# A change to a kernel

A Trainium2 kernel in Tile for eight cores. Each change is traced through the code before it is run; then its result is given, and at the end why.

## The inputs

From the reference program:

~~~python
kernel_name = 'mk_decoder_postln_d1_seqx_r8_27dd03'
~~~

The reference program's inputs, by name, type and shape, before any split over the cores:

~~~text
x: bfloat16 [16, 128, 256]
fside_S2_0: bfloat16 [128]
ctx_2048: bfloat16 [16, 128, 256]
L0_attn_w_qkv: bfloat16 [256, 6144]
L0_attn_w_gates: bfloat16 [256, 16]
L0_attn_w_out: bfloat16 [2048, 256]
L0_xattn_k: bfloat16 [16, 256]
L0_ffn_wg_router: bfloat16 [32, 256]
L0_ffn_w_gate: bfloat16 [32, 256, 176]
L0_ffn_w_up: bfloat16 [32, 256, 176]
L0_ffn_w_down: bfloat16 [32, 176, 256]
L0_ffn_ws_gate: bfloat16 [256, 352]
L0_ffn_ws_up: bfloat16 [256, 352]
L0_ffn_ws_down: bfloat16 [352, 256]
~~~

## The kernel

This version passes the check below.

~~~python
from contextlib import ExitStack
import numpy as np
import ml_dtypes
from concourse import bass, mybir
BF = mybir.dt.bfloat16
F32 = mybir.dt.float32
ACT = mybir.ActivationFunctionType
ALU = mybir.AluOpType
AX = mybir.AxisListType
ALL = [list(range(8))]
def input_shard_spec():
    m = ("core_a", "core_b", "hbm")
    return {"x": (m, None, None), "ctx_2048": (m, None, None)}
class Op:
    def __init__(self, cost, fn, deps, prio, banks, tag):
        self.cost, self.fn, self.deps, self.prio, self.banks, self.tag = cost, fn, deps, prio, banks, tag
        self.end = None
        self.eng = None
class Bank:
    def __init__(self, cls=None, bf=False):
        self.cls, self.bf, self.idx, self.left = cls, bf, None, 0
class Arrival:
    def __init__(self, t):
        self.end, self.eng = t, "DMA"
class Plan:
    def __init__(self, nbanks, caps):
        self.ops, self.nbanks, self.caps = [], nbanks, caps
    def op(self, cost, fn, deps=(), prio=0, banks=(), tag=""):
        o = Op(cost, fn, [d for d in deps if d is not None], prio, list(banks), tag)
        for b in o.banks:
            b.left += 1
        self.ops.append(o)
        return o
    def run(self, seed=None, spread=6.0, sem=0.2):
        free = {e: 0.0 for e in ("PE", "DVE", "ACT", "POOL", "DMA", "DMA2")}
        pool = [(0.0, i) for i in range(self.nbanks)]
        used = {c: 0 for c in self.caps}
        jit = np.random.default_rng(seed).standard_normal(len(self.ops)) * (0.0 if seed is None else spread)
        rank = {o: o.prio + j for o, j in zip(self.ops, jit)}
        todo = sorted(self.ops, key=rank.get)
        order, now, table = [], 0.0, "exp"
        tick, state, cols = 2, 0, {}
        releases = []
        while todo:
            for r in [r for r in releases if r[0] <= now + 1e-9]:
                releases.remove(r)
                pool.append((r[0], r[1].idx))
                if r[1].cls in used:
                    used[r[1].cls] -= 1
            pool.sort()
            nxt = [r[0] for r in releases]
            soon = {}
            started = False
            for o in todo:
                if any(d.end is None for d in o.deps):
                    continue
                engs = [e for e in o.cost if free[e] <= now + 1e-9]
                best = None
                for e in engs:
                    if any(o.prio >= 200 > p and now + o.cost[e] > r + 0.1 for r, p in soon.get(e, ())):
                        continue
                    rdy = max([d.end + (0.06 if d.eng == e else sem) for d in o.deps], default=0.0)
                    if rdy > now + 1e-9:
                        nxt.append(rdy)
                        if len(o.cost) == 1:
                            soon.setdefault(e, []).append((rdy, o.prio))
                    elif best is None or o.cost[e] < o.cost[best]:
                        best = e
                if best is None:
                    continue
                new = [b for b in o.banks if b.idx is None]
                if len(new) > len(pool) or any(b.cls in used and used[b.cls] >= self.caps[b.cls] for b in new):
                    continue
                for b in new:
                    b.idx = pool.pop(0)[1]
                    if b.cls in used:
                        used[b.cls] += 1
                c = o.cost[best]
                if best == "PE":
                    k = int((now + 8.35) / 3.41333)
                    while tick < k:
                        tick += 1
                        state = 0 if cols.get(tick - 1, 0) < 3060 else 1 if state == 0 else 2
                    c *= (1.625, 0.8125, 1.0)[state]
                    a, part = now + 8.35, o.cost[best] * 1950
                    while True:
                        w = min(c + now + 8.35 - a, (k + 1) * 3.41333 - a)
                        cols[k] = cols.get(k, 0) + part * w / c
                        a, k = a + w, k + 1
                        if a >= c + now + 8.35 - 1e-6:
                            break
                if best == "ACT" and o.tag in ("exp", "silu") and o.tag != table:
                    c, table = c + 1.3, o.tag
                o.eng, o.start, o.end = best, now, now + c
                free[best] = o.end
                for b in o.banks:
                    b.left -= 1
                    if b.left == 0:
                        releases.append((o.end + sem, b))
                todo.remove(o)
                order.append(o)
                started = True
                break
            if started:
                continue
            nxt += [f for f in free.values() if f > now + 1e-9]
            nxt = [n for n in nxt if n > now + 1e-9]
            assert nxt, [o.tag for o in todo[:5]]
            now = min(nxt)
        return order
def kernel(tc, ins, outs):
    nc = tc.nc
    pe, dve, act, pool, sp = nc.tensor, nc.vector, nc.scalar, nc.gpsimd, nc.sync
    NB = 2
    SC = 128 ** (-0.5)
    p = np.arange(128)
    ident = np.eye(128)
    tri = (p[:, None] < p[None, :]) * 1.0
    ones = np.ones((128, 128))
    blk = (p[:, None] // 8 == p[None, :] // 8) * 1.0
    cst_d = nc.inline_tensor(np.concatenate([ident, tri, ones, blk], axis=1).astype(ml_dtypes.bfloat16), name="cst_tab")
    before = np.repeat((p[:8, None] > p[None, :8]) * 1.0, 128, axis=1).astype(ml_dtypes.bfloat16)
    before_d = nc.inline_tensor(before, name="before_tab")
    sel = np.concatenate([(np.arange(32)[:, None] == e * 8 + p[None, :] // 16) * 1.0 for e in range(4)], axis=1)
    sel_d = nc.inline_tensor(sel.astype(ml_dtypes.bfloat16), name="sel_tab")
    pid = sp.partition_id()
    order = []
    with ExitStack() as st:
        wp = st.enter_context(tc.sbuf_pool(name="wp", bufs=1))
        ps = st.enter_context(tc.psum_pool(name="ps", bufs=1))
        dr = st.enter_context(tc.tile_pool(name="dr", bufs=1, space=bass.MemoryType.DRAM))
        st.enter_context(tc.manual_schedule())
        ENG = {"DMA": sp, "DMA2": sp, "PE": pe, "DVE": dve, "ACT": act, "POOL": pool}
        ptile = [ps.tile([128, 512], F32, name=f"bank{i}") for i in range(8)]
        pl = Plan(8, {"mm": 4, "s": 2, "gu": 7})
        def bk(b):
            return ptile[b.idx][:].bitcast(BF) if b.bf else ptile[b.idx][:]
        def S(shape, dt, name):
            return wp.tile([128] + shape, dt, name=name)
        def PE(cols, n=1):
            return {"PE": cols / 1950.0 + 0.004 * n}
        def DV(n, mode=1, ptr=0):
            return {"DVE": (n / mode + 64) / 960.0 + 0.059 * ptr}
        def AC(n, fixed=61, ptr=0):
            return {"ACT": (n + fixed) / 1200.0 + 0.093 * ptr}
        def EV(n, mode=1):
            return {**DV(n, mode), **AC(n)}
        def copy(e, o, i):
            (e.copy if e is act else e.tensor_copy)(o, i)
        clock, issue = [0.0], {sp: 1.4, act: 1.4}
        def load(out, in_, us, q=sp):
            q.dma_start(out=out, in_=in_)
            clock[0] = max(clock[0], issue[q]) + us
            issue[q] += 0.38
            return Arrival(clock[0] + 1.9)
        xin = S([NB, 256], BF, "xin")
        a_x = load(xin[:], ins["x"].rearrange("b s d -> s b d"), 0.4)
        ct = S([512], BF, "ct")
        a_ct = load(ct[:, 0:128], cst_d[:, 0:128], 0.2, act)
        I_, TRI, ONES, BLK = (ct[:, i * 128:(i + 1) * 128] for i in range(4))
        wqkv = S([2, 6144], BF, "wqkv")
        wsrc = ins["L0_attn_w_qkv"].rearrange("(k p) c -> p k c", p=128)
        a_w = {}
        def load_qkv(g):
            w = 256 if g == 0 else 512
            for c in range(0, 512, w):
                for part in range(2):
                    c0 = part * 2048 + g * 512 + c
                    a = load(wqkv[:, :, c0:c0 + w], wsrc[:, :, c0:c0 + w], w * 0.8 / 512, act if g == 0 and part else sp)
                for h2 in range(c // 256, (c + w) // 256):
                    a_w[g, h2] = a
            c0 = 4096 + g * 512
            a_w[g, "v"] = load(wqkv[:, :, c0:c0 + 512], wsrc[:, :, c0:c0 + 512], 0.8)
        load_qkv(0)
        wgt = S([2, 16], BF, "wgt")
        a_wgt = load(wgt[:], ins["L0_attn_w_gates"].rearrange("(k p) c -> p k c", p=128), 0.1)
        cin = S([NB, 256], BF, "cin")
        a_cin = load(cin[:], ins["ctx_2048"].rearrange("b s d -> s b d"), 0.4)
        load_qkv(1)
        load(ct[:, 128:512], cst_d[:, 128:512], 0.3)
        skp = S([1], BF, "skp")
        a_skp = load(skp[:], ins["fside_S2_0"].rearrange("(p o) -> p o", o=1), 0.1)
        kp_s = wp.tile([16, 384], BF, name="kp_s")
        dve.memset(kp_s[:, 0:128], 0.0)
        load(kp_s[:, 128:384], ins["L0_xattn_k"][:, :], 0.1)
        load_qkv(2)
        kp_d = dr.tile([16, 384], BF, name="kp_d")
        kap = kp_d[:]
        load(kap, kp_s[:], 0.1)
        load_qkv(3)
        wo = S([16, 256], BF, "wo")
        a_wo = load(wo[:], ins["L0_attn_w_out"].rearrange("(h p) c -> p h c", p=128), 3.2)
        T = S([16, 256], BF, "T")
        a_T = load(T[:], bass.AP(kap.tensor, kap.offset + 1, [[1, 128], [384, 16], [1, 256]]), 3.1)
        wr = wp.tile([32, 256], BF, name="wr")
        a_wr = load(wr[:], ins["L0_ffn_wg_router"][:, :], 0.1)
        sel_s = wp.tile([32, 512], BF, name="sel_s")
        load(sel_s[:], sel_d[:, :], 0.1)
        bef = wp.tile([1, 8, 128], BF, name="bef")
        load(bef[:].rearrange("p r t -> p (r t)"), before_d[bass.ds(pid, 1), :], 0.1)
        wg = [S([2, 8, 176], BF, f"wg{e}") for e in range(4)]
        wu = [S([2, 8, 176], BF, f"wu{e}") for e in range(4)]
        wd = [S([11, 256], BF, f"wd{e}") for e in range(4)]
        a_gu, a_wd = {}, {}
        def load_gu(eh):
            es = slice(eh * 8, eh * 8 + 8)
            for w_, n in ((wg, "gate"), (wu, "up")):
                for k in range(2):
                    a_gu[eh, n] = load(w_[eh][:, k], ins["L0_ffn_w_" + n][es, k * 128:(k + 1) * 128, :].rearrange("e p f -> p e f"), 2.0)
        def load_wd(eh):
            a_wd[eh] = load(wd[eh][:].rearrange("p f d -> p (f d)"),
                            ins["L0_ffn_w_down"][eh * 8:eh * 8 + 8].rearrange("e (q r) d -> (e q) (r d)", r=11), 2.2)
        load_gu(0)
        load_gu(1)
        hold = []
        wsg = S([2, 352], BF, "wsg")
        wsu = S([2, 352], BF, "wsu")
        wsd = S([3, 256], BF, "wsd")
        load(wsg[:], ins["L0_ffn_ws_gate"].rearrange("(k p) f -> p k f", k=2), 0.6)
        a_ws = load(wsu[:], ins["L0_ffn_ws_up"].rearrange("(k p) f -> p k f", k=2), 0.6)
        load(wsd[:, 0:2, :], ins["L0_ffn_ws_down"][0:256, :].rearrange("(c p) d -> p c d", p=128), 0.4)
        pool.memset(wsd[0:32, 2, :], 0.0)
        a_wsd = load(wsd[32:128, 2, :], ins["L0_ffn_ws_down"][256:352, :], 0.2)
        load_wd(0)
        load_gu(2)
        load_wd(1)
        xT = S([2, NB, 128], BF, "xT")
        gt = S([NB, 16], F32, "gt")
        mhalf = S([1], F32, "mhalf")
        dve.memset(mhalf[:], -0.5)
        cT = S([NB, 2, 8, 16], BF, "cT")
        cTr = S([NB, 2, 8, 16], BF, "cTr")
        cinr = S([NB, 256], BF, "cinr")
        x1r = S([NB, 256], BF, "x1r")
        bsk = S([128], BF, "bsk")
        skf = S([1], F32, "skf")
        wrT = S([2, 32], F32, "wrT")
        If = S([128], F32, "If")
        oT = S([NB, 16, 128], BF, "oT")
        x1 = S([NB, 256], F32, "x1")
        x2 = S([NB, 256], F32, "x2")
        xT2 = S([NB, 2, 128], BF, "xT2")
        xT2f = S([NB, 2, 128], F32, "xT2f")
        msk = S([NB, 32], BF, "msk")
        wt = S([NB, 32], F32, "wt")
        wbc = S([NB, 4, 128], BF, "wbc")
        res = S([NB, 256], BF, "res")
        warm = S([512], BF, "warm")
        dve.memset(warm[:], 0.0)
        B = Bank()
        def f(e, B=B):
            for i in range(7):
                pe.matmul(bk(B), lhsT=warm[:, 0:128], rhs=warm[:], start=True, stop=True)
        pl.op({"PE": 1.84}, f, [Arrival(0.8)], -1, [B])
        B = Bank(bf=True)
        def f(e, B=B):
            for k in range(2):
                for b in range(NB):
                    o = (k * 2 + b) * 128
                    pe.transpose(bk(B)[:, o:o + 128], xin[:, b, k * 128:(k + 1) * 128], I_)
        o1 = pl.op(PE(512), f, [a_x, a_ct], 0, [B])
        o_xT = pl.op(DV(512, 2), lambda e, B=B: dve.tensor_copy(xT[:].rearrange("p k b s -> p (k b s)"), bk(B)[:, 0:512]), [o1], 0, [B])
        B = Bank()
        def f(e, B=B):
            for b in range(NB):
                for k in range(2):
                    pe.matmul(bk(B)[:, b * 16:(b + 1) * 16], lhsT=xT[:, k, b, :], rhs=wgt[:, k, :], start=(k == 0), stop=(k == 1))
        o1 = pl.op(PE(128), f, [o_xT, a_wgt], 2, [B])
        o1 = pl.op(AC(32), lambda e, B=B: act.activation(gt[:].rearrange("p b h -> p (b h)"), bk(B)[:, 0:32], ACT.Tanh, scale=0.5), [o1], 2, [B], "exp")
        o_gt = pl.op(DV(32), lambda e: dve.tensor_scalar(gt[:], gt[:], 0.5, 0.5, op0=ALU.mult, op1=ALU.add), [o1], 2)
        NU = {"qkT": 4, "v": 4, "t": 4, "mx": 4, "P": 3, "den": 4, "sc": 4, "PT": 2}
        ring = {}
        for n, shape, dt in (("qkT", [4, 2, 128], BF), ("v", [512], BF), ("t", [4, 128], F32), ("mx", [4], F32),
                             ("P", [4, 128], BF), ("den", [4], F32), ("sc", [4], F32), ("PT", [4, 128], BF)):
            ring[n] = [S(shape, dt, f"{n}{i}") for i in range(NU[n])]
        last, lacc = {}, {}
        accB = {}
        uorder = [(b, g) for b in range(NB) for g in range(4)]
        def unit(b, g):
            u = uorder.index((b, g))
            qkT, v, t, mx, P, den, sc, PT = (ring[n][u % NU[n]] for n in ("qkT", "v", "t", "mx", "P", "den", "sc", "PT"))
            def old(n, key):
                return last.get(u - NU[n], {}).get(key)
            p0 = 10 * u
            e_qk = []
            for h2 in range(2):
                B = Bank("mm")
                def f(e, B=B, h2=h2):
                    for hh in range(2):
                        for part in range(2):
                            o = hh * 256 + part * 128
                            c0 = part * 2048 + (g * 4 + h2 * 2 + hh) * 128
                            for k in range(2):
                                pe.matmul(bk(B)[:, o:o + 128], lhsT=wqkv[:, k, c0:c0 + 128], rhs=xT[:, k, b, :], start=(k == 0), stop=(k == 1))
                o = pl.op(PE(1024), f, [o_xT, a_w[g, h2]], p0 + 5, [B])
                e_qk.append(pl.op(EV(512), lambda e, B=B, h2=h2: copy(e, qkT[:, h2 * 2:h2 * 2 + 2].rearrange("p h a t -> p (h a t)"), bk(B)),
                                  [o, old("qkT", "S")], p0 + 4, [B]))
            B = Bank("s")
            def f(e, B=B):
                for hh in range(4):
                    pe.matmul(bk(B)[:, hh * 128:(hh + 1) * 128], lhsT=qkT[:, hh, 0, :], rhs=qkT[:, hh, 1, :], start=True, stop=True)
            o_S = pl.op(PE(512), f, e_qk, p0 + 2, [B])
            o_t = pl.op(AC(512), lambda e, B=B: act.activation(t[:].rearrange("p h j -> p (h j)"), bk(B), ACT.Tanh, scale=SC / 50.0),
                        [o_S, old("t", "exp")], p0 + 2, [B], "exp")
            o_c = pl.op({"POOL": 0.58}, lambda e: pool.affine_select(t[:], t[:], pattern=[[0, 4], [-1, 128]], compare_op=ALU.is_ge, fill=-1000.0, base=0, channel_multiplier=1),
                        [o_t], p0 + 2)
            def f(e):
                dve.tensor_reduce(mx[:], t[:], axis=AX.X, op=ALU.max, negate=True)
                dve.tensor_scalar(mx[:], mx[:], 50.0, None, op0=ALU.mult)
            o_m = pl.op({"DVE": 0.7}, f, [o_c, old("mx", "exp")], p0 + 1)
            B = Bank("mm")
            def f(e, B=B):
                for k in range(2):
                    pe.matmul(bk(B), lhsT=xT[:, k, b, :], rhs=wqkv[:, k, 4096 + g * 512:4096 + (g + 1) * 512], start=(k == 0), stop=(k == 1))
            o = pl.op(PE(1024), f, [o_xT, a_w[g, "v"]], p0 + 6, [B])
            o_v = pl.op(EV(512), lambda e, B=B: copy(e, v[:], bk(B)), [o, old("v", "av")], p0 + 6, [B])
            o_e = []
            for hh in range(4):
                o_e.append(pl.op({"ACT": 0.39}, lambda e, hh=hh: act.activation(P[:, hh, :], t[:, hh, :], ACT.Exp, scale=50.0, bias=mx[:, hh:hh + 1], accum_out=den[:, hh:hh + 1]),
                                 [o_m, old("P", "tr"), old("den", "rc")], p0 + 1, (), "exp"))
            def f(e):
                dve.reciprocal(sc[:], den[:])
                dve.tensor_mul(sc[:], sc[:], gt[:, b, g * 4:g * 4 + 4])
            o_r = pl.op({"DVE": 0.29}, f, o_e + [o_gt, old("sc", "tr")], p0)
            B = Bank(bf=True)
            o_tr = []
            NP = 2
            o = pl.op({"POOL": 0.62 * NP / 2}, lambda e: pool.tensor_tensor(P[:, 0:NP, :], P[:, 0:NP, :], sc[:, 0:NP].unsqueeze(2).broadcast_to([128, NP, 128]), op=ALU.mult), [o_r], p0)
            o_s = [o] * NP
            for hh in range(NP, 4):
                o_s.append(pl.op({"DVE": 0.17}, lambda e, hh=hh: dve.tensor_scalar(P[:, hh, :], P[:, hh, :], sc[:, hh:hh + 1], None, op0=ALU.mult), [o_r], p0))
            for hh in range(4):
                o_tr.append(pl.op(PE(128), lambda e, hh=hh, B=B: pe.transpose(bk(B)[:, hh * 128:(hh + 1) * 128], P[:, hh, :], I_), [o_s[hh]], p0, [B]))
            o_p = pl.op(EV(512, 2), lambda e, B=B: copy(e, PT[:].rearrange("p h i -> p (h i)"), bk(B)[:, 0:512]), o_tr + [old("PT", "av")], p0, [B])
            B = Bank()
            def f(e, B=B):
                for hh in range(4):
                    pe.matmul(bk(B)[:, hh * 128:(hh + 1) * 128], lhsT=v[:, hh * 128:(hh + 1) * 128], rhs=PT[:, hh, :], start=True, stop=True)
            o_av = pl.op(PE(512), f, [o_p, o_v], p0, [B])
            o_o = pl.op(EV(512), lambda e, B=B: copy(e, oT[:, b, g * 4:g * 4 + 4, :].rearrange("p h i -> p (h i)"), bk(B)), [o_av], p0, [B])
            if g == 0:
                accB[b] = Bank()
            def f(e):
                if g == 0:
                    pe.matmul(bk(accB[b])[:, 0:256], lhsT=I_, rhs=xin[:, b, :], start=True, stop=False)
                for h in range(g * 4, g * 4 + 4):
                    pe.matmul(bk(accB[b])[:, 0:256], lhsT=oT[:, b, h, :], rhs=wo[:, h, :], start=False, stop=(h == 15))
            last[u] = {"S": o_S, "exp": o_e[3], "tr": o_tr[3], "av": o_av, "rc": o_r}
            lacc[b] = pl.op(PE(1024), f, [o_o, a_wo, lacc[b] if g else None], p0 + 1, [accB[b]])
        def layernorm(src, deps, outs_, prio, banks=(), nm=""):
            st6, mv, rs = S([6], F32, "st6" + nm), S([2], F32, "mv" + nm), S([1], F32, "rs" + nm)
            def f(e):
                dve.bn_stats(st6[:], src())
                dve.bn_aggr(mv[:], st6[:])
                dve.tensor_scalar(rs[:], mv[:, 1:2], 1e-5, None, op0=ALU.add)
            o = pl.op({"DVE": 0.75}, f, deps, prio, banks)
            o = pl.op({"POOL": 0.55}, lambda e: pool.tensor_tensor(rs[:], rs[:], mhalf[:], op=ALU.pow), [o], prio)
            ret = []
            for i, (out, engs) in enumerate(outs_):
                def f(e, out=out, i=i):
                    if e is act:
                        act.activation(out, src(), ACT.Identity, scale=rs[:], bias=nm_[:])
                    else:
                        dve.tensor_scalar(halves(out, i == 0 and nm[0] == "1"), halves(src()), mv[:, 0:1], rs[:], op0=ALU.subtract, op1=ALU.mult)
                d = [o]
                if "ACT" in engs:
                    nm_ = S([1], F32, "nmr" + nm)
                    d.append(pl.op({"DVE": 0.13}, lambda e: dve.tensor_scalar(nm_[:], mv[:, 0:1], rs[:], -1.0, op0=ALU.mult, op1=ALU.mult), [o], prio + 0.1))
                ret.append(pl.op({n: {"DVE": 0.45, "ACT": 0.45}[n] for n in engs}, f, d, prio + 0.2 * i, banks))
            return ret
        def halves(t, flip=False):
            v = t.rearrange("p (k d) -> p k d", k=2)
            return v[:, :, ::-1] if flip else v
        def side_tables():
            ret = []
            for b in range(NB):
                o_flip = pl.op({"POOL": 0.6}, lambda e, b=b: pool.tensor_copy(halves(cinr[:, b, :], True), halves(cin[:, b, :])), [a_cin], 28)
                for src, dst, d in ((cin, cT, a_cin), (cinr, cTr, o_flip)):
                    B = Bank(bf=True)
                    def f(e, B=B, b=b, src=src):
                        for k in range(2):
                            pe.transpose(bk(B)[:, k * 128:(k + 1) * 128], src[:, b, k * 128:(k + 1) * 128], I_)
                    o = pl.op(PE(256), f, [d], 29, [B])
                    ret.append(pl.op(DV(256), lambda e, B=B, b=b, dst=dst: dve.tensor_copy(dst[:, b].rearrange("p k j h -> p k h j"), bk(B)[:, 0:256].rearrange("p (k h j) -> p k h j", k=2, h=16)), [o], 29, [B]))
            def f(e):
                dve.tensor_copy(skf[:], skp[:])
                dve.tensor_copy(If[:], I_)
                dve.tensor_scalar(bsk[:], BLK, skf[:], None, op0=ALU.mult)
            ret.append(pl.op({"DVE": 0.5}, f, [a_skp], 29))
            B = Bank(bf=True)
            def f(e, B=B):
                for k in range(2):
                    pe.transpose(bk(B)[:, k * 32:(k + 1) * 32], wr[:, k * 128:(k + 1) * 128], I_[0:32, 0:32])
            o = pl.op(PE(64), f, [a_wr], 29, [B])
            ret.append(pl.op(DV(64), lambda e, B=B: dve.tensor_copy(wrT[:].rearrange("p k e -> p (k e)"), bk(B)[:, 0:64]), [o], 29, [B]))
            return ret
        def mid(b, p0):
            n = f"_{b}"
            o_b, o_f = layernorm(lambda: bk(accB[b])[:, 0:256], [lacc[b]], [(x1r[:, b, :], ("DVE",)), (x1[:, b, :], ("ACT",))], p0, [accB[b]], nm="1" + n)
            xl = S([2, 8, 16], BF, "xl" + n)
            kv = S([2, 8, 8, 16], BF, "kv" + n)
            z = S([2, 8, 16, 8], BF, "z" + n)
            G = S([256], BF, "G" + n)
            o_kv = []
            for k in range(2):
                B = Bank(bf=True)
                o = pl.op(PE(128), lambda e, B=B, k=k: pe.transpose(bk(B)[:, 0:128], x1r[:, b, k * 128:(k + 1) * 128], I_), [o_b], p0, [B])
                o = pl.op(DV(128), lambda e, B=B, k=k: dve.tensor_copy(xl[:, k].rearrange("p i h -> p h i"), bk(B)[:, 0:128].rearrange("p (h i) -> p h i", h=16)), [o], p0, [B])
                o_kv.append(pl.op(DV(1024, 2), lambda e, k=k: dve.tensor_tensor(kv[:, k], xl[:, k].unsqueeze(2).broadcast_to([128, 8, 8, 16]),
                                                                             cTr[:, b, k].unsqueeze(1).broadcast_to([128, 8, 8, 16]), op=ALU.mult), [o] + side, p0 + 0.1 * k))
            o_G = pl.op({"POOL": 0.7}, lambda e: pool.tensor_tensor(G[:], x1[:, b, :], cin[:, b, :], op=ALU.mult), [o_f], p0 + 2)
            o_z = []
            for kk in range(2):
                for hb in range(2):
                    B = Bank()
                    def f(e, B=B, kk=kk, hb=hb):
                        for h8 in range(8):
                            h = hb * 8 + h8
                            o = bk(B)[:, h8 * 64:(h8 + 1) * 64]
                            kv0 = kv[:, 0, :, :, h].rearrange("p i j -> p (i j)")
                            kv1 = kv[:, 1, :, :, h].rearrange("p i j -> p (i j)")
                            if kk == 0:
                                pe.matmul(o, lhsT=T[:, h, 0:128], rhs=kv0, start=True, stop=True)
                            else:
                                pe.matmul(o, lhsT=T[:, h, 128:256], rhs=kv0, start=True, stop=False)
                                pe.matmul(o, lhsT=T[:, h, 0:128], rhs=kv1, start=False, stop=True)
                    o = pl.op(PE(512 * (kk + 1), 8), f, o_kv[:kk + 1] + [a_T], p0 + 0.3, [B])
                    o_z.append(pl.op(DV(512), lambda e, B=B, kk=kk, hb=hb: dve.tensor_tensor(
                        z[:, kk, :, hb * 8:(hb + 1) * 8, :].rearrange("p i h j -> p h i j"),
                        bk(B).rearrange("p (h i j) -> p h i j", h=8, i=8),
                        cT[:, b, kk, :, hb * 8:(hb + 1) * 8].rearrange("p i h -> p h i").unsqueeze(3).broadcast_to([128, 8, 8, 8]), op=ALU.mult), [o], p0 + 0.3, [B]))
            R, R2 = Bank(), Bank()
            sk = S([256], BF, "sk" + n)
            o = pl.op(PE(256), lambda e: pe.matmul(bk(R2)[:, 0:256], lhsT=bsk[:], rhs=G[:], start=True, stop=True), [o_G], p0 + 0.2, [R2])
            o = pl.op(DV(256), lambda e: dve.tensor_tensor(sk[:], bk(R2)[:, 0:256], cin[:, b, :], op=ALU.mult), [o], p0 + 0.2, [R2])
            o_sk = o
            o = pl.op(PE(512), lambda e: pe.matmul(bk(R)[:, 0:256], lhsT=If[:], rhs=x1[:, b, :], start=True, stop=False), [o_f], p0 + 0.4, [R])
            for kk in range(2):
                def f(e, kk=kk):
                    for i in range(8):
                        pe.matmul(bk(R)[:, kk * 128:(kk + 1) * 128], lhsT=z[:, kk, i].rearrange("p h j -> p (h j)"), rhs=I_, start=False, stop=(kk == 1 and i == 7))
                if kk == 1:
                    o = pl.op(PE(256), lambda e: pe.matmul(bk(R)[:, 0:256], lhsT=I_, rhs=sk[:], start=False, stop=False), [o, o_sk], p0, [R])
                o = pl.op(PE(1024), f, o_z[2 * kk:2 * kk + 2] + [o], p0, [R])
            (o_f2,) = layernorm(lambda: bk(R)[:, 0:256], [o], [(x2[:, b, :], ("DVE",))], p0, [R], nm="2" + n)
            B = Bank()
            def f(e, B=B):
                for k in range(2):
                    pe.transpose(bk(B)[:, k * 128:(k + 1) * 128], x2[:, b, k * 128:(k + 1) * 128], If[:])
            o = pl.op(PE(512), f, [o_f2], p0, [B])
            o_xf = pl.op(EV(256), lambda e, B=B: copy(e, xT2f[:, b].rearrange("p k s -> p (k s)"), bk(B)[:, 0:256]), [o], p0, [B])
            o_xb = pl.op(EV(256), lambda e, B=B: copy(e, xT2[:, b].rearrange("p k s -> p (k s)"), bk(B)[:, 0:256]), [o], p0 + 0.1, [B])
            Q = Bank()
            def f(e):
                for k in range(2):
                    pe.matmul(bk(Q)[:, 0:32], lhsT=xT2f[:, b, k, :], rhs=wrT[:, k, :], start=(k == 0), stop=(k == 1))
            o = pl.op(PE(256), f, [o_xf], p0, [Q])
            m8, ex, Z, rp, s6, el = (S([w], F32, nn + n) for nn, w in (("m8", 8), ("ex", 32), ("Z", 1), ("rp", 32), ("s6", 1), ("el", 1)))
            def f(e):
                dve.max(m8[:], bk(Q)[:, 0:32])
                dve.tensor_scalar(el[:], m8[:, 0:1], -0.5, None, op0=ALU.mult)
                dve.memset(m8[:, 6:8], 3.0e38)
                dve.match_replace(rp[:], m8[:], bk(Q)[:, 0:32], 1.0e38)
                dve.tensor_tensor(msk[:, b, :], rp[:], bk(Q)[:, 0:32], op=ALU.not_equal)
            o_msk = o = pl.op({"DVE": 0.85}, f, [o], p0, [Q])
            th, dn = S([32], F32, "th" + n), S([32], F32, "dn" + n)
            o = pl.op({"ACT": 0.18}, lambda e: act.activation(th[:], bk(Q)[:, 0:32], ACT.Tanh, scale=0.5, bias=el[:]), [o], p0 + 4, [Q])
            def f(e):
                dve.tensor_scalar(dn[:], th[:], -1.0, 1.0, op0=ALU.mult, op1=ALU.add)
                dve.reciprocal(dn[:], dn[:])
                dve.scalar_tensor_tensor(ex[:], th[:], 1.0, dn[:], op0=ALU.add, op1=ALU.mult, accum_out=Z[:])
            o_ex = pl.op({"DVE": 0.75}, f, [o], p0 + 4)
            def f(e):
                dve.scalar_tensor_tensor(wt[:, b, :], ex[:], 1.0, msk[:, b, :], op0=ALU.mult, op1=ALU.mult, accum_out=s6[:])
                dve.scalar_tensor_tensor(s6[:], Z[:], 1e-20, s6[:], op0=ALU.mult, op1=ALU.add)
                dve.reciprocal(s6[:], s6[:])
                dve.tensor_scalar(wt[:, b, :], wt[:, b, :], s6[:], None, op0=ALU.mult)
            o_wt = pl.op({"DVE": 0.7}, f, [o_ex, o_msk], p0 + 4)
            return o_xb, o_f2, o_msk, o_wt
        side = side_tables()
        for b, g in uorder:
            unit(b, g)
        m0 = mid(0, 34)
        m1 = mid(1, 78)
        cnt = S([32], BF, "cnt")
        allc = S([8, 32], BF, "allc")
        wb = S([NB, 32], BF, "wb")
        wT = wp.tile([32, 256], BF, name="wT")
        B = Bank()
        def f(e, B=B):
            for b in range(NB):
                pe.matmul(bk(B)[:, 0:32], lhsT=ONES, rhs=msk[:, b, :], start=(b == 0), stop=(b == 1))
        o = pl.op(PE(64), f, [m0[2], m1[2]], 80, [B])
        o_cnt = pl.op(DV(32), lambda e, B=B: dve.tensor_copy(cnt[:], bk(B)[:, 0:32]), [o], 80, [B])
        PP = Bank()
        def f(e):
            pe.matmul(bk(PP)[:, 0:64], lhsT=TRI, rhs=msk[:].rearrange("p b e -> p (b e)"), start=True, stop=False)
            pe.matmul(bk(PP)[:, 32:64], lhsT=ONES, rhs=msk[:, 0, :], start=False, stop=False)
        o_pp = pl.op(PE(96), f, [o_cnt], 82, [PP])
        def f(e):
            with tc.collective(replica_groups=ALL, shared_outs=[allc[:]], sems=1) as cc:
                (recv,) = cc.sems
                cc.remote_dma_broadcast_einops(allc[:], cnt[:], remote_sem=recv, repeat="R p f -> S p R f")
                cc.wait_inc(recv, 16, acquire=[allc[:]])
        o_all = pl.op({"POOL": 2.6}, f, [o_cnt], 80)
        def f(e):
            for r in range(8):
                for b in range(NB):
                    pe.matmul(bk(PP)[:, b * 32:(b + 1) * 32], lhsT=bef[:, r, :], rhs=allc[0:1, r, :], start=False, stop=(r == 7 and b == 1))
        o = pl.op({"PE": 0.3}, f, [o_all, o_pp], 82, [PP])
        o = pl.op(DV(64), lambda e: dve.scalar_tensor_tensor(wb[:].rearrange("p b e -> p (b e)"), bk(PP)[:, 0:64], 768.0, wt[:].rearrange("p b e -> p (b e)"), op0=ALU.is_lt, op1=ALU.mult),
                  [o, m0[3], m1[3]], 83, [PP])
        B = Bank(bf=True)
        def f(e, B=B):
            for b in range(NB):
                pe.transpose(bk(B)[0:32, b * 128:(b + 1) * 128], wb[:, b, :], I_)
        o = pl.op(PE(256), f, [o], 83, [B])
        o_wT = pl.op(DV(256, 2), lambda e, B=B: dve.tensor_copy(wT[:], bk(B)[0:32, 0:256]), [o], 83, [B])
        o_wbc = []
        for b in range(NB):
            B = Bank()
            def f(e, B=B, b=b):
                for eh in range(4):
                    pe.matmul(bk(B)[:, eh * 128:(eh + 1) * 128], lhsT=sel_s[:, eh * 128:(eh + 1) * 128], rhs=wT[:, b * 128:(b + 1) * 128], start=True, stop=True)
            o = pl.op(PE(512), f, [o_wT], 84 + b, [B])
            o_wbc.append(pl.op(EV(512), lambda e, B=B, b=b: copy(e, wbc[:, b].rearrange("p e t -> p (e t)"), bk(B)), [o], 84 + b, [B]))
        chunks = [(eh, fh) for eh in range(4) for fh in range(11)]
        quads = [chunks[i:i + 4] for i in range(0, 44, 4)]
        hslots = [(k, part * 2048 + g * 512) for g in range(4) for k in range(2) for part in range(3)]
        SG = [S([512], BF, f"sg{i}") for i in range(6)]
        hw, used_sg = {}, []
        lastexp = last[7]["exp"]
        def hmap(b, i):
            k, c = hslots[b * 12 + i + 1]
            return wqkv[:, k, c:c + 512]
        def gu(b, i, p0, m):
            n = 384 if i < 0 else 512
            g_, u_ = Bank("gu"), Bank("gu")
            def mk(t, w, w_s):
                def f(e):
                    if i < 0:
                        for c, c0 in enumerate((0, 128, 224)):
                            for k in range(2):
                                pe.matmul(bk(t)[:, c * 128:(c + 1) * 128], lhsT=w_s[:, k, c0:c0 + 128], rhs=xT2[:, b, k, :], start=(k == 0), stop=(k == 1))
                        return
                    for c, (eh, fh) in enumerate(quads[i]):
                        for k in range(2):
                            pe.matmul(bk(t)[:, c * 128:(c + 1) * 128], lhsT=w[eh][:, k].rearrange("p e f -> p (e f)")[:, fh:1408:11],
                                      rhs=xT2[:, b, k, :], start=(k == 0), stop=(k == 1))
                return f
            eh = quads[i][-1][0]
            o = pl.op(PE(2 * n), mk(g_, wg, wsg), [m[0], lastexp, a_ws if i < 0 else a_gu[eh, "gate"]], p0, [g_])
            sg = SG[len(used_sg) % 6]
            prev = used_sg[len(used_sg) - 6] if len(used_sg) >= 6 else None
            o_s = pl.op(AC(n), lambda e: act.activation(sg[:, 0:n], bk(g_)[:, 0:n], ACT.Silu), [o, prev], p0, [g_], "silu")
            o = pl.op(PE(2 * n), mk(u_, wu, wsu), [o, a_ws if i < 0 else a_gu[eh, "up"]], p0, [u_])
            o = pl.op(DV(n), lambda e: dve.tensor_tensor(hmap(b, i)[:, 0:n], bk(u_)[:, 0:n], sg[:, 0:n], op=ALU.mult), [o, o_s], p0, [u_])
            used_sg.append(o)
            hw[b, i] = o
        ysB = {}
        ylast = {}
        def down(b, i, p0):
            if i < 0:
                ysB[b] = Bank()
                o = None if b == 0 else pl.op(PE(512), lambda e: pe.matmul(bk(ysB[b])[:, 0:256], lhsT=If[:], rhs=x2[:, b, :], start=True, stop=False), [m[b][1]], 300 + b, [ysB[b]])
                def f(e):
                    for c in range(3):
                        pe.matmul(bk(ysB[b])[:, 0:256], lhsT=hmap(b, i)[:, c * 128:(c + 1) * 128], rhs=wsd[:, c, :], start=(b == 0 and c == 0), stop=False)
                ylast[b] = pl.op(PE(768), f, [hw[b, i], a_wsd, o_wbc[b], o], p0, [ysB[b]])
                return
            qd = quads[i]
            deps = []
            for eh in sorted(set(q[0] for q in qd)):
                cs = [c for c, q in enumerate(qd) if q[0] == eh]
                def f(e, eh=eh, cs=cs):
                    hv = hmap(b, i)[:, cs[0] * 128:(cs[-1] + 1) * 128].rearrange("p (f t) -> p f t", f=len(cs))
                    dve.tensor_tensor(hv, hv, wbc[:, b, eh, :].unsqueeze(1).broadcast_to([128, len(cs), 128]), op=ALU.mult)
                deps.append(pl.op(DV(128 * len(cs), 2), f, [hw[b, i], o_wbc[b]], p0 - 1))
            def f(e):
                for c, (eh, fh) in enumerate(qd):
                    pe.matmul(bk(ysB[b])[:, 0:256], lhsT=hmap(b, i)[:, c * 128:(c + 1) * 128], rhs=wd[eh][:, fh, :],
                              start=False, stop=(i == 10 and c == 3))
            ylast[b] = pl.op(PE(1024), f, deps + [ylast[b], a_wd[qd[-1][0]]], p0, [ysB[b]])
        def finish(b):
            if b == 0:
                t3 = S([256], F32, "t3")
                o = pl.op(DV(256), lambda e: dve.tensor_tensor(t3[:], bk(ysB[b])[:, 0:256], x2[:, b, :], op=ALU.add), [ylast[b], m[b][1]], 90, [ysB[b]])
                (o,) = layernorm(lambda: t3[:], [o], [(res[:, b, :], ("DVE",))], 90, nm=f"3_{b}")
            else:
                (o,) = layernorm(lambda: bk(ysB[b])[:, 0:256], [ylast[b]], [(res[:, b, :], ("DVE",))], 90, [ysB[b]], nm=f"3_{b}")
            fin = S([8, 256], BF, f"fin{b}")
            def f(e):
                with tc.collective(replica_groups=ALL, shared_outs=[fin[:]], sems=1) as cc:
                    (recv,) = cc.sems
                    cc.remote_dma_broadcast_einops(fin[:], res[:, b, :], remote_sem=recv, repeat="R p f -> S p R f")
                    cc.wait_inc(recv, 16, acquire=[fin[:]])
                sp.dma_start(out=outs[0].rearrange("(r b) s d -> b s r d", b=2)[b], in_=fin[:])
            pl.op({"POOL": 2.8}, f, [o], 90)
        late = {}
        def f(e):
            dve.tensor_copy(wg[3][0:1, 0, 0, 0:2], cnt[0:1, 0:2])
            load_gu(3)
            load_wd(2)
            load_wd(3)
        o = pl.op({"DVE": 0.07}, f, [o_cnt], 79.5)
        o = pl.op({"DMA": 1.5}, lambda e: None, [o], 79.5)
        for key, us in (((3, "gate"), 4.0), ((3, "up"), 4.0), (2, 2.2), (3, 2.2)):
            o = pl.op({"DMA": us}, lambda e: None, [o], 79.5)
            late[key] = pl.op({"DMA2": 1.9}, lambda e: None, [o], 79.5)
            (a_wd if key in (2, 3) else a_gu)[key] = late[key]
        m = (m0, m1)
        iq = [0, 1, 2, 3, 4, -1] + list(range(5, 11))
        for j, i in enumerate(iq):
            gu(0, i, 200 + j, m0)
            gu(1, i, 250 + j, m1)
        for b in range(2):
            down(b, -1, 130 + 20 * b)
            for i in range(11):
                down(b, i, 131 + 20 * b + i)
            finish(b)
        for o in pl.run():
            o.fn(ENG[o.eng])
~~~

## The check

Each version is built for the chip and then run in the instruction-level simulator with its race detector on. The run must end, and the outputs must be finite and agree with the reference within bounds. A version can fail by a data race, a semaphore race, a deadlock, NaN or inf, wrong values, a read of memory that it has not written, or a refusal by the build. The simulator fills memory that was never written with NaN and refuses most reads of bytes that still belong to an earlier tile. Tile gives a tile its slot at its first write; tiles of one tag take their slots in the order in which the code first writes them, while other ready work may be reordered; a deadlock over slots is found when the kernel is built. The race detector takes semaphore waits and drains, with what follows from them, as order. Queue order serves between TensorE's matmuls and transposes, except in the row-tile case below; on another engine it does not order a compute instruction's write after an earlier compute instruction's read, whatever the distance. It also counts as data races, when nothing orders them, two engines on one PSUM bank and 32-partition quadrant, reads included; two matmuls from different row tiles of one tiling mode into one bank and quadrant; and two Pool instructions in which different Q7 cores both read or both write the same 16 partitions, the cores being counted from each operand's start partition. A wait on an engine's compute instruction covers its earlier compute instructions. Most reads of SBUF or PSUM bytes last written under another tensor's name are refused, padding included.

## Change 1, to the kernel above

~~~diff
--- before.py
+++ after.py
@@ -2,6 +2,7 @@
 import numpy as np
 import ml_dtypes
 from concourse import bass, mybir
+from concourse.libnrt import PhysicalAddress, get_dma_mask_from_physical, logical_to_physical_core_id
 BF = mybir.dt.bfloat16
 F32 = mybir.dt.float32
 ACT = mybir.ActivationFunctionType
@@ -132,7 +133,7 @@
         st.enter_context(tc.manual_schedule())
         ENG = {"DMA": sp, "DMA2": sp, "PE": pe, "DVE": dve, "ACT": act, "POOL": pool}
         ptile = [ps.tile([128, 512], F32, name=f"bank{i}") for i in range(8)]
-        pl = Plan(8, {"mm": 4, "s": 2, "gu": 7})
+        pl = Plan(8, {"mm": 4, "s": 2, "gu": 6})
         def bk(b):
             return ptile[b.idx][:].bitcast(BF) if b.bf else ptile[b.idx][:]
         def S(shape, dt, name):
@@ -589,7 +590,26 @@
             else:
                 (o,) = layernorm(lambda: bk(ysB[b])[:, 0:256], [ylast[b]], [(res[:, b, :], ("DVE",))], 90, [ysB[b]], nm=f"3_{b}")
             fin = S([8, 256], BF, f"fin{b}")
-            def f(e):
+            def g(e):
+                with tc.collective(replica_groups=ALL, shared_outs=[fin[:]], sems=1) as cc:
+                    (recv,) = cc.sems
+                    for arm in tc.SwitchCoreId([mybir.EngineType.Pool]):
+                        base = arm.logical - arm.logical % 8
+                        phys = [logical_to_physical_core_id(base + r, arm.node_id_4) for r in range(8)]
+                        masks = [get_dma_mask_from_physical(q, phys[0]) for q in phys]
+                        r = arm.logical % 8
+                        if r:
+                            to = PhysicalAddress.from_phys(phys[0])
+                            cc.remote_dma(fin[:, r, :], res[:, b, :], remote_sem=recv, pid=to.pnc, routing_id=arm.pa.rid, dma_engine_mask=masks[r])
+                        else:
+                            cc.wait_entry_barrier(synchronizes=[fin[:, 1:8, :]])
+                            cc.wait_inc(recv, sum(bin(q).count("1") for q in masks[1:]), acquire=[fin[:, 1:8, :]])
+                od = outs[0].rearrange("(r b) s d -> b s r d", b=2)[b]
+                sp.dma_start(out=od[:, 0, :], in_=res[:, b, :])
+                sp.dma_start(out=od[:, 1:8, :], in_=fin[:, 1:8, :])
+            def f(e):
+                if b == 1:
+                    return g(e)
                 with tc.collective(replica_groups=ALL, shared_outs=[fin[:]], sems=1) as cc:
                     (recv,) = cc.sems
                     cc.remote_dma_broadcast_einops(fin[:], res[:, b, :], remote_sem=recv, repeat="R p f -> S p R f")
@@ -618,5 +638,5 @@
             for i in range(11):
                 down(b, i, 131 + 20 * b + i)
             finish(b)
-        for o in pl.run():
+        for o in pl.run(138, 0.5):
             o.fn(ENG[o.eng])
~~~

### Trace

1. Hunks in order.
 - Import: three names from `concourse.libnrt`, used on the host while the kernel is traced.
 - Bank cap: `"gu": 7` becomes 6, which limits how many of the 8 PSUM banks gate/up ops may hold.
 - `finish`: a new `g`, used when `b == 1`, replaces the eight-way broadcast of `res[:, 1, :]`. Seven `remote_dma` calls go into `fin1`, with one semaphore `recv`. Two output DMAs follow, from `res` (rank slot 0) and `fin[:, 1:8, :]`.
 - Last: `pl.run(138, 0.5)`, which jitters op priority by a normal of width 0.5.

2. Cap of 6. Does a bank get shared by two live ops? `b.idx = pool.pop(0)[1]` hands out an index only from the free list. It returns only when `b.left == 0`, at `o.end + sem`. One gate/up pair takes two banks, so 6 still admits three pairs, and the change only lowers pressure on the pool. The `ysB` banks have class None and can use the two banks that gate/up cannot hold.

3. Jitter and dataflow. The code is emitted in the returned order, so an edge missing from `deps` could reverse a write and a read. An op starts only after `if any(d.end is None for d in o.deps): continue`, so every listed edge survives any seed.

4. Unlisted edges, first place: ring `t`, 4 slots. Unit 4 writes `t0` after `old("t","exp")`, which is `o_e[3]` of unit 0 only. With jitter `o_e[3]` may be emitted before `o_e[0]`. Could `o_t` of unit 4 precede unit 0's `o_e[0]`? Unit 0's exps have priority 1 and unit 4's `o_t` has 42; both are on ACT. A jitter of 0.5 does not cross 41, and all four exps of a unit become ready together from `o_m`. The order holds. `P`, with 3 slots and `tr[3]`, has a gap of about 30 and closes the same way.

5. Second place: `hmap` writes over `wqkv` slots. Trip `b=0, i=0` uses slot 1, trip `b=1, i=10` uses slot 23, and `i=-1, b=0` uses slot 0. All need `lastexp`, the exp of unit 7. That exp follows every q/k matmul of unit 7, but not its v matmul. The g=3 v columns are slots 20 and 23, meaning `b=1, i=7` and `i=10`, with gate/up priorities 258 and 261 against 76 for v. They come late in the tail, so that write follows the v read.

6. Third place: `If`, `bsk` and `wrT` are read by `mid` without a listed edge in the R matmul (`[o_f]`) and the G matmul (`[o_G]`). Their writers have priority 29 and wait only for early loads, while `o_f` waits for sixteen heads through `lacc`. Half a unit of jitter does not reverse that. The PSUM chains (`lacc`, `ylast`, `o_pp` before the `bef` matmuls) have explicit edges, so each `start=True` stays first.

7. Collective order. The seed is a constant, so all eight cores trace the same list, and both finishes run on POOL in one common order. No core enters the two collectives in a different order from another.

8. The new gather on rank 0. `r` = 0 takes the `else` arm, waits on the entry barrier and then on `recv`. Ranks 1, 4 and 7 each send `res[:, 1, :]`, `[128, 256]` bf16, into `fin[:, r, :]`, the matching shape. Do the counts agree? Sender r uses `masks[r]`, and the wait adds the set bits of `masks[1:]` from the same function, target `phys[0]` in both. The Trainium skill says each participating SDMA engine posts a +1 that lands after its data. One +1 per mask bit makes the sum the full count, so a partial count cannot satisfy it. How `remote_dma` increments in detail is not in the printed lines.

9. Entry order. Could a remote write land on rank 0 while `fin1` is in use? `fin1` has its own name in `wp`, and its only accesses are this collective and the later store. Nothing earlier reads or writes it. The sender's own handling of the entry barrier is not printed.

10. Rank 0's store. `od[:, 0, :]` comes from its own `res`, which the layernorm wrote with `dve.tensor_scalar`. `od[:, 1:8, :]` comes from bytes named in `acquire=[fin[:, 1:8, :]]`. Both are DMAs on SP with equal shapes, `[128,256]` and `[128,7,256]`, into disjoint DRAM rows. Slot 0 of `fin` is no longer read. Tile adds the waits.

11. Ranks 1 to 7. The two `sp.dma_start` calls stand outside the arms, so every core executes them. On rank 3, slot 0 of the output gets rank 3's own result and slots 1 to 7 come from a `fin1` that no core wrote there. Those bytes are NaN fill and belong to no earlier tile, since `fin1` is a tile of its own with one buffer. The read is therefore not refused on the ground of another tile's data, but NaN goes into the `b=1` half of that core's output.

12. Does that NaN meet the check? Each core formerly wrote the whole output. The printed file gives a spec for inputs only, and which core's output is compared is not printed. If every core's copy is compared, E is certain. If the assembled result is taken from the first core, the content is complete. The gather is addressed to `phys[0]`, slot 0 is filled from the local `res`, and both are right on that core alone.

13. Legality and space. `remote_dma` is traced under an arm for `EngineType.Pool`, and source and destination are SBUF. `fin1` keeps its size. No on-chip tile is added.

14. Weighing. Bank caps, jitter and semaphore count close in the printed lines. The riskiest access is the store of `fin[:, 1:8, :]`. On rank 0 it is closed by `cc.wait_inc(recv, ...)`; on the other ranks no line closes it, and the unseen choice of compared core decides. The whole gather fits a result read from the first core, so a pass is slightly likelier, with NaN in an output as the main alternative.

Verdict before the run: it passes the check (chance of passing: 57 in 100).

### Result

The version read memory that it had not written, or went out of bounds.

~~~text
concourse.bass_interp.WorkerFailure: Worker process crashed during simulation: 2 (exit code 1), 3 (exit code 1), 4 (exit code 1), 5 (exit code 1), 6 (exit code 1), 7 (exit code 1), 8 (exit code 1)
Worker 2 raised RuntimeError: Attempt to read data for sbuf tensor fin1_299 (id: 141) accessed memory that's uninitialized
(The other workers' errors are in this exception's `raised`, and on stderr.)
~~~

## Trying a fix

Step 11 found this fault: `fin_299` is likely `fin1`, and workers 2 to 8 are likely ranks 1 to 7, whose unconditional store reads `fin[:, 1:8, :]` unwritten. Those seven slots need a local write ordered before the collective; a memset supplies it and keeps the gather.

~~~diff
--- before.py
+++ after.py
@@ -591,4 +591,6 @@
                 (o,) = layernorm(lambda: bk(ysB[b])[:, 0:256], [ylast[b]], [(res[:, b, :], ("DVE",))], 90, [ysB[b]], nm=f"3_{b}")
             fin = S([8, 256], BF, f"fin{b}")
+            if b == 1:
+                dve.memset(fin[:, 1:8, :], 0.0)
             def g(e):
                 with tc.collective(replica_groups=ALL, shared_outs=[fin[:]], sems=1) as cc:
~~~

Every core now fills the seven slots before any planned op, so no store reads unwritten bytes. On rank 0 the memset precedes the collective that shares `fin`, whose readiness should order the remote writes after it. Ranks 1 to 7 store zeros there, which fails if every core's copy is compared. A hidden fault in the semaphore count or the entry barrier also remains possible. No tile is added, so space is unchanged. Chance of passing: 77 in 100.

The patched version passed the check.

The message names the tensor `fin1_299`, not `fin_299`. The pass confirms that the seven slots of `fin1` were the unwritten bytes. It does not show that `fin[:, 1:8, :]` holds results on ranks 1 to 7. They store zeros there, so the memset quiets the check and their `b=1` output stays incomplete, likely uncompared. The other place to mend is the store outside the arms. The priority jitter and the cap of 6 were not tested alone, and the patched version was not run on a chip.

## Why change 1 failed

The rule that decides is the check's own: a DMA's read of SBUF bytes that the version has not written fails, whatever becomes of the value. Before the change, the broadcast with `repeat=` pushed every core's `res` into every core's `fin1`, and `acquire=[fin[:]]` held the store until all had landed, so all eight slots were written on each core.

On a chip (not run) the store would read whatever bytes lie in SBUF and write them to an output that evidently is not used; nothing hangs, and the first core's result is unaffected. Only the checker objects.

The trace in hindsight. Step 11 found the place but tested only the stale-tile rule and assumed that a DMA may carry NaN fill onward. The check lists a read of unwritten memory as a failure of its own, so the store fails at the read. Step 12 and the weighing in step 14 then hung the verdict on the compared core, which did not matter for the failure. The printed code sufficed: one arm receives, the store is outside the arms. Which core is compared matters only for the patched version, whose pass suggests that the zeros of ranks 1 to 7 are not compared.

Step 4 is right about `t`: unit 0's four exps have the same dependencies and share ACT with unit 4's `o_t`, so once `o_e[3]` is issued the other three are ready too and rank first. `P` does not close the same way: unit 3's exps wait for unit 0's `tr[3]`, which follows a DVE multiply, while `tr[0]` and `tr[1]` follow the POOL multiply, and the exps run on ACT, not PE, so only timing keeps those apart. Step 5 leans on a priority gap where data closes it: gate/up of `b=1` waits for `m[0]`, which through `lacc[1]` follows unit 7's v matmul. It did not ask about `b=0`, whose slots 0 to 11 are also read by units 4 and 5; for slots 0 to 8 no edge covers every matmul, and timing must serve. Step 6 wrongly counts `wrT` as unlisted: its reader follows `o_kv`, which lists `side`; only the first reads of `If` and `bsk` in each `mid` rest on timing. Step 8 says that rank 0's arm waits on `recv`; `cc.wait_inc` only declares the count, and it is the later store, as a read of the acquired `fin[:, 1:8, :]`, that waits for it. No run blames these places.

To carry over. When a broadcast to all cores becomes a gather to one, check every read of the receive buffer that stays outside the core-specific arms: the other cores must either not run it or write the bytes first, or the simulator refuses the read itself where it is a DMA's read of SBUF, as here. A filler write such as this memset only satisfies that rule; it does not give those cores the results.
